# Placement of the shared-expert weight load (ws1) in the sync engine's instruction stream of a cross-attention plus MoE kernel

A Trainium2 kernel in raw Bass, reviewed for correctness before it was run.

## The reference

~~~python
import numpy as np
import jax
import jax.numpy as jnp
def _softmax(x, axis=-1):
    return jax.nn.softmax(x, axis=axis)
def _gelu(x):
    return jax.nn.gelu(x, approximate=True)
def _silu(x):
    return jax.nn.silu(x)
def _sigmoid(x):
    return jax.nn.sigmoid(x)
def _layernorm(x, axis=-1, eps=1e-05):
    m = jnp.mean(x, axis=axis, keepdims=True)
    v = jnp.var(x, axis=axis, keepdims=True)
    return (x - m) / jnp.sqrt(v + eps)
def _scatter_add(tgt, idx, src, axis=0):
    return tgt.at[idx].add(src)
def _segment_sum(src, seg, n):
    return jax.ops.segment_sum(src, seg, n)
kernel_name = 'mk_xattn_ffn_d1_seqx_r4_6858bc'
def setup_inputs(seed: int=0):
    np.random.seed(seed)
    _w = jnp.asarray
    def _rec_inputs():
        import jax
        import jax.numpy as jnp
        _rk = jax.random.key(seed)
        x = -0.0002928 + 1 * jax.random.normal(jax.random.fold_in(_rk, 1), (8, 256, 256), jnp.float32)
        _lenS = 256 - jax.random.randint(jax.random.fold_in(_rk, 7), (8,), 0, max(1, 256 // 4) + 1, jnp.int32)
        _lenS2 = 120 - jax.random.randint(jax.random.fold_in(_rk, 8), (8,), 0, max(1, 120 // 4) + 1, jnp.int32)
        _ctx_1024P = jax.random.normal(jax.random.fold_in(_rk, 11), (8, 16, 256), jnp.float32)
        _ctx_1024c = jax.random.dirichlet(jax.random.fold_in(_rk, 511), 0.3 * jnp.ones((16,), jnp.float32), (8, 120))
        _ctx_1024t = jnp.einsum('bsk,bkd->bsd', _ctx_1024c, _ctx_1024P)
        _ctx_1024t = _ctx_1024t * jax.lax.rsqrt(jnp.mean(jnp.square(_ctx_1024t)) + 1e-12) * 0.953939
        ctx_1024 = -1.39393e-06 + 0.999914 * (_ctx_1024t + 0.3 * jax.random.normal(jax.random.fold_in(_rk, 611), (8, 120, 256), jnp.float32))
        _validS = jnp.arange(256)[None, :] < _lenS[:, None]
        _validS2 = jnp.arange(120)[None, :] < _lenS2[:, None]
        _causal = jnp.tril(jnp.ones((256, 256), dtype=bool))
        mask_BxSxS2_bk1 = jnp.broadcast_to(_validS2[:, None, :], (8, 256, 120))
        return (x, ctx_1024, mask_BxSxS2_bk1)
    x, ctx_1024, mask_BxSxS2_bk1 = _rec_inputs()
    def _L0_xattn_setup():
        import jax, jax.numpy as jnp
        import numpy as np
        B, T, C = (2, 512, 256)
        H, DQK, DV = (16, 64, 64)
        def _split_heads(x, d):
            b, t, _ = x.shape
            return x.reshape(b, t, H, d).transpose(0, 2, 1, 3)
        key = jax.random.key(seed)
        ks = jax.random.split(key, 8)
        s = 0.03
        Q = jax.random.normal(ks[0], (B, T, C), jnp.float32)
        K = jax.random.normal(ks[1], (B, T, C), jnp.float32)
        V = jax.random.normal(ks[2], (B, T, C), jnp.float32)
        mask = jnp.broadcast_to(jnp.triu(jnp.ones((T, T), bool), 1), (B, T, T))
        Wq = jax.random.normal(ks[3], (C, H * DQK), jnp.float32) * s
        Wk = jax.random.normal(ks[4], (C, H * DQK), jnp.float32) * s
        Wv = jax.random.normal(ks[5], (C, H * DV), jnp.float32) * s
        Wo = jax.random.normal(ks[6], (H * DV, C), jnp.float32) * s
        bq = jnp.zeros((H * DQK,), jnp.float32)
        bk = jnp.zeros((H * DQK,), jnp.float32)
        bv = jnp.zeros((H * DV,), jnp.float32)
        bo = jnp.zeros((C,), jnp.float32)
        return {'Q': Q, 'K': K, 'V': V, 'mask': mask, 'Wq': Wq, 'bq': bq, 'Wk': Wk, 'bk': bk, 'Wv': Wv, 'bv': bv, 'Wo': Wo, 'bo': bo}
    _L0_xattn_all = _L0_xattn_setup()
    _L0_xattn_in = {k: v for k, v in _L0_xattn_all.items() if k in ('Wq', 'bq', 'Wk', 'bk', 'Wv', 'bv', 'Wo', 'bo')}
    del _L0_xattn_all
    def _L0_ffn_setup():
        import jax, jax.numpy as jnp
        import numpy as np
        B, S, H = (2, 512, 256)
        F = 1024
        E = 8
        TOP_K = 2
        SHARED_SCALE = 0.1
        EPS = 1e-09
        def _moe_forward(x3, Wg, W1, b1, W2, b2, Ws1, bs1, Ws2, bs2):
            b, s, h = x3.shape
            x = x3.reshape(-1, h)
            T = x.shape[0]
            logits = x @ Wg
            probs = jax.nn.softmax(logits, axis=-1)
            vals, idx = jax.lax.top_k(probs, TOP_K)
            weights = vals / (jnp.sum(vals, axis=-1, keepdims=True) + EPS)
            cw = jnp.zeros((T, E), dtype=x.dtype).at[jnp.arange(T)[:, None], idx].set(weights)
            hpre = jnp.einsum('th,ehf->tef', x, W1) + b1
            act = jax.nn.silu(hpre)
            y = jnp.einsum('tef,efh->teh', act, W2) + b2
            out = jnp.einsum('te,teh->th', cw, y)
            shared = jax.nn.silu(x @ Ws1 + bs1) @ Ws2 + bs2
            out = out + SHARED_SCALE * shared
            return out.reshape(b, s, h)
        key = jax.random.key(seed)
        ks = jax.random.split(key, 10)
        sc = 0.02
        return {'hidden_states': jax.random.normal(ks[0], (B, S, H), dtype=jnp.float32), 'Wg': jax.random.normal(ks[1], (H, E), dtype=jnp.float32) * sc, 'W1': jax.random.normal(ks[2], (E, H, F), dtype=jnp.float32) * sc, 'b1': jnp.zeros((E, F), dtype=jnp.float32), 'W2': jax.random.normal(ks[3], (E, F, H), dtype=jnp.float32) * sc, 'b2': jnp.zeros((E, H), dtype=jnp.float32), 'Ws1': jax.random.normal(ks[4], (H, F), dtype=jnp.float32) * sc, 'bs1': jnp.zeros((F,), dtype=jnp.float32), 'Ws2': jax.random.normal(ks[5], (F, H), dtype=jnp.float32) * sc, 'bs2': jnp.zeros((H,), dtype=jnp.float32)}
    _L0_ffn_all = _L0_ffn_setup()
    _L0_ffn_in = {k: v for k, v in _L0_ffn_all.items() if k in ('Wg', 'W1', 'b1', 'W2', 'b2', 'Ws1', 'bs1', 'Ws2', 'bs2')}
    del _L0_ffn_all
    return {'x': x, 'ctx_1024': ctx_1024, 'mask_BxSxS2_bk1': mask_BxSxS2_bk1, 'L0_xattn_Wq': _L0_xattn_in['Wq'], 'L0_xattn_bq': _L0_xattn_in['bq'], 'L0_xattn_Wk': _L0_xattn_in['Wk'], 'L0_xattn_bk': _L0_xattn_in['bk'], 'L0_xattn_Wv': _L0_xattn_in['Wv'], 'L0_xattn_bv': _L0_xattn_in['bv'], 'L0_xattn_Wo': _L0_xattn_in['Wo'], 'L0_xattn_bo': _L0_xattn_in['bo'], 'L0_ffn_Wg': _L0_ffn_in['Wg'], 'L0_ffn_W1': _L0_ffn_in['W1'], 'L0_ffn_b1': _L0_ffn_in['b1'], 'L0_ffn_W2': _L0_ffn_in['W2'], 'L0_ffn_b2': _L0_ffn_in['b2'], 'L0_ffn_Ws1': _L0_ffn_in['Ws1'], 'L0_ffn_bs1': _L0_ffn_in['bs1'], 'L0_ffn_Ws2': _L0_ffn_in['Ws2'], 'L0_ffn_bs2': _L0_ffn_in['bs2']}
def reference(x, ctx_1024, mask_BxSxS2_bk1, L0_xattn_Wq, L0_xattn_bq, L0_xattn_Wk, L0_xattn_bk, L0_xattn_Wv, L0_xattn_bv, L0_xattn_Wo, L0_xattn_bo, L0_ffn_Wg, L0_ffn_W1, L0_ffn_b1, L0_ffn_W2, L0_ffn_b2, L0_ffn_Ws1, L0_ffn_bs1, L0_ffn_Ws2, L0_ffn_bs2):
    import jax
    import jax.numpy as jnp
    def _L0_xattn_ref(Q, K, V, mask, Wq, bq, Wk, bk, Wv, bv, Wo, bo):
        import jax, jax.numpy as jnp
        import numpy as np
        B, T, C = (2, 512, 256)
        H, DQK, DV = (16, 64, 64)
        def _split_heads(x, d):
            b, t, _ = x.shape
            return x.reshape(b, t, H, d).transpose(0, 2, 1, 3)
        q = _split_heads(Q @ Wq + bq, DQK)
        k = _split_heads(K @ Wk + bk, DQK)
        v = _split_heads(V @ Wv + bv, DV)
        scores = jnp.einsum('bhqd,bhkd->bhqk', q, k) / jnp.sqrt(jnp.float32(DQK))
        scores = jnp.where(mask[:, None, :, :], -jnp.inf, scores)
        weights = jax.nn.softmax(scores, axis=-1)
        attn = jnp.einsum('bhqk,bhkd->bhqd', weights, v)
        out = attn.transpose(0, 2, 1, 3).reshape(Q.shape[0], Q.shape[1], H * DV)
        return out @ Wo + bo
    def _L0_ffn_ref(hidden_states, Wg, W1, b1, W2, b2, Ws1, bs1, Ws2, bs2):
        import jax, jax.numpy as jnp
        import numpy as np
        B, S, H = (2, 512, 256)
        F = 1024
        E = 8
        TOP_K = 2
        SHARED_SCALE = 0.1
        EPS = 1e-09
        def _moe_forward(x3, Wg, W1, b1, W2, b2, Ws1, bs1, Ws2, bs2):
            b, s, h = x3.shape
            x = x3.reshape(-1, h)
            T = x.shape[0]
            logits = x @ Wg
            probs = jax.nn.softmax(logits, axis=-1)
            vals, idx = jax.lax.top_k(probs, TOP_K)
            weights = vals / (jnp.sum(vals, axis=-1, keepdims=True) + EPS)
            cw = jnp.zeros((T, E), dtype=x.dtype).at[jnp.arange(T)[:, None], idx].set(weights)
            hpre = jnp.einsum('th,ehf->tef', x, W1) + b1
            act = jax.nn.silu(hpre)
            y = jnp.einsum('tef,efh->teh', act, W2) + b2
            out = jnp.einsum('te,teh->th', cw, y)
            shared = jax.nn.silu(x @ Ws1 + bs1) @ Ws2 + bs2
            out = out + SHARED_SCALE * shared
            return out.reshape(b, s, h)
        return _moe_forward(hidden_states, Wg, W1, b1, W2, b2, Ws1, bs1, Ws2, bs2)
    x = x + _L0_xattn_ref(_layernorm(x, axis=-1), ctx_1024, ctx_1024, mask_BxSxS2_bk1, L0_xattn_Wq, L0_xattn_bq, L0_xattn_Wk, L0_xattn_bk, L0_xattn_Wv, L0_xattn_bv, L0_xattn_Wo, L0_xattn_bo)
    x = x + _L0_ffn_ref(_layernorm(x, axis=-1), L0_ffn_Wg, L0_ffn_W1, L0_ffn_b1, L0_ffn_W2, L0_ffn_b2, L0_ffn_Ws1, L0_ffn_bs1, L0_ffn_Ws2, L0_ffn_bs2)
    return x
_drawn_inputs = setup_inputs
def setup_inputs(seed=0):
    import zlib
    import numpy as np
    out = dict(_drawn_inputs(seed))
    spreads = {'L0_xattn_bq': (0.0, 0.61),
     'L0_xattn_bk': (0.0, 0.8),
     'L0_xattn_bv': (0.0, 0.1),
     'L0_xattn_bo': (0.0, 0.1),
     'L0_ffn_b1': (0.0, 0.334),
     'L0_ffn_b2': (0.0, 0.1),
     'L0_ffn_bs1': (0.0, 0.8),
     'L0_ffn_bs2': (0.0, 0.8)}
    factors = {'L0_ffn_Ws1': 5.721, 'L0_ffn_Ws2': 5.41}
    for name, (base, spread) in spreads.items():
        noise = np.random.default_rng([zlib.crc32(name.encode()), seed]).standard_normal(out[name].shape)
        drawn = base * np.exp(spread * noise) if base else spread * noise
        out[name] = jnp.asarray(drawn.astype(out[name].dtype))
    for name, factor in factors.items():
        out[name] = (out[name] * factor).astype(out[name].dtype)
    return out
~~~

## The kernel before

This version deadlocked:

~~~text
DeadlockException: Deadlock detected!
simulate(): machine quiescent with 35 timeline(s) still parked — deadlock:
  core 0 I-1867: parked on SemWait { wait: SyncWait { sync_type: semaphore, id: 139, ant_name: Some("ex"), wait_mode: sem_ge_imm, wait_value: Some(55), wait_reg: None }, receive_overhead_ns: 7 }
  core 0 I-1869: parked on DeviceAcquire { device: Engine { engine: DVE, component: WAIT_STAGE }, role: OTHER, parts: DeviceParts { mask: 65535, mode: 0 } }
  core 0 I-1871: parked on DeviceAcquire { device: Engine { engine: DVE, component: WAIT_STAGE }, role: OTHER, parts: DeviceParts { mask: 65535, mode: 0 } }
  core 0 I-1873: parked on DeviceAcquire { device: Engine { engine: DVE, component: WAIT_STAGE }, role: OTHER, parts: DeviceParts { mask: 65535, mode: 0 } }
  core 0 I-262: parked on SemWait { wait: SyncWait { sync_type: semaphore, id: 191, ant_name: Some("p_hi"), wait_mode: sem_ge_imm, wait_value: Some(30), wait_reg: None }, receive_overhead_ns: 0 }
  core 0 I-4569: parked on SemWait { wait: SyncWait { sync_type: semaphore, id: 159, ant_name: Some("ws1_in"), wait_mode: sem_ge_imm, wait_value: Some(16), wait_reg: None }, receive_overhead_ns: 8 }
  core 0 I-4571: parked on DeviceAcquire { device: Engine { engine: Activation, component: WAIT_STAGE }, role: OTHER, parts: DeviceParts { mask: 65535, mode: 0 } }
  core 0 I-4573: parked on DeviceAcquire { device: Engine { engine: Activation, component: WAIT_STAGE }, role: OTHER, parts: DeviceParts { mask: 65535, mode: 0 } }
[cut]
~~~

Parts that the change does not touch are left out, as marked.

~~~python
import concourse.bass as bass
from concourse import mybir
from contextlib import ExitStack
F32 = mybir.dt.float32
F32R = mybir.dt.float32r
BF16 = mybir.dt.bfloat16
I32 = mybir.dt.int32
U32 = mybir.dt.uint32
U8 = mybir.dt.uint8
ALU = mybir.AluOpType
ACT = mybir.ActivationFunctionType
AX = mybir.AxisListType
def xattn_moe_kernel(nc, x, ctx_in, mask, wq, bq, wk, bk, wv, bv, wo, bo,
                     wg, w1, b1, w2, b2, ws1, bs1, ws2, bs2, out):
    B, S, C = x.shape
    SK = ctx_in.shape[1]
    HD = wq.shape[1]
    D = 64
    P = 128
    KC = C // P
    PAIRS = HD // P
    TILES = B * S // P
    GB = 2
    G = B // GB
    GT = TILES // G
    QT = S // P
    GW = GT * P
    N = G * PAIRS
    EPS = 1e-5
    SHARED = 0.1
    SCALE = D ** -0.5
    NE = wg.shape[1]
    F = w1.shape[2]
    NF = F // P
    TE = TILES * NE
    NBLK = 2 * TILES + NE - 1
    NOBODY = B * S
    ROW = C + 9
    MASKED = -1e30
    U = 4
    XU = 6
    WCOLS = KC * HD
    HALF = HD // 2
    NBIAS = 3 * PAIRS + NF + NE * NF
    es = ExitStack()
    with es:
        def sem(name):
            return es.enter_context(nc.semaphore(name))
        def sb(name, shape, dt, stack=es):
            return stack.enter_context(nc.sbuf_tensor(name, shape, dt))
# ... lines 51 to 64 left out
        w.close()
        wv_raw, _wv = sb("wv_raw", [P, WCOLS], F32), sb("wv_rest", [P, WCOLS], F32)
        wk_raw, _wk = sb("wk_raw", [P, WCOLS], F32), sb("wk_rest", [P, WCOLS], F32)
        wq_raw, w1b1 = sb("wq_raw", [P, WCOLS], F32), sb("w1b1", [P, WCOLS], F32)
        wo_raw, w1b3 = sb("wo_raw", [P, WCOLS], F32), sb("w1b3", [P, WCOLS], F32)
        aT_hi = sb("aT_hi", [P, PAIRS, GW], F32R)
        aT_lo = sb("aT_lo", [P, PAIRS, GW], F32R)
        xT_hi = sb("xT_hi", [P, KC, GW], F32R)
        xT_lo = sb("xT_lo", [P, KC, GW], F32R)
        xg = sb("xg", [P, GT, C], F32)
        bias_t = sb("bias_t", [P, NBIAS], F32)
        brows = sb("brows", [NBIAS, P], F32)
        bo_bc = sb("bo_bc", [P, C], F32)
        bs2_bc = sb("bs2_bc", [P, C], F32)
        padrow = sb("padrow", [P, ROW], F32)
        startsi = sb("startsi", [P, NE], I32)
        ebi = sb("ebi", [P, 2, NBLK], I32)
        lg = sb("lg", [P, TILES, NE], F32)
        wg_raw = sb("wg_raw", [P, KC, NE], F32)
        wg_hi = sb("wg_hi", [P, KC, NE], F32R)
        wg_lo = sb("wg_lo", [P, KC, NE], F32R)
        stats = sb("stats", [P, GT, 6], F32)
        mv = sb("mv", [P, GT, 2], F32)
        rstd = sb("rstd", [P, GT], F32)
        fence = sb("fence", [P, 1], F32)
        vareps = sb("vareps", [P, GT], F32)
        mhalf = sb("mhalf", [P, GT], F32)
        epst = sb("epst", [P, GT], F32)
        nmax = sb("nmax", [P, 2, 2, GT], F32)
        ssum = sb("ssum", [P, 2, 2, GT], F32)
        rsum = sb("rsum", [P, 2, 2, GT], F32)
        below = sb("below", [P, P], BF16)
        onesb = sb("onesb", [P, P], BF16)
        iotas = sb("iotas", [P, NE + TILES + NBLK], I32)
        ones8 = sb("ones8", [P, NE], F32)
        reset = sb("reset", [P, NE, TILES], F32)
        CW = 512
        NPIECES = NE * NF * C // CW
        W2_AT = [{0: 0, 1: 0, 4: 0, 5: 0, 6: 0, 12: 2, 20: 2, 26: 2}.get(n, 0 if n > 27 else 2 if n % PAIRS in (0, 7) else 1) for n in range(N)]
        assert sum(W2_AT) == NPIECES
        w2s = nc.dram_tensor("w2s", (2 * NE * P, NF * C), F32, kind="Internal").ap()
        slots = nc.dram_tensor("slots", (NBLK * P, ROW), F32, kind="Internal").ap()
        z = ExitStack()
        zg_hi = sb("zg_hi", [P, G - 1, KC, GW], F32R, z)
        zg_lo = sb("zg_lo", [P, G - 1, KC, GW], F32R, z)
        a = ExitStack()
        ctxb = sb("ctxb", [SK, GB, C], F32, a)
        masku = sb("masku", [P, GT, SK], U8, a)
        maskb = sb("maskb", [P, GT, SK], BF16, a)
        cT_hi = sb("cT_hi", [P, KC, GB * SK], F32R, a)
        cT_lo = sb("cT_lo", [P, KC, GB * SK], F32R, a)
        vals = sb("vals", [SK, GB, HD], F32, a)
        qh = sb("qh", [P, 2, GW], F32, a)
        kh = sb("kh", [P, 2, GB * SK], F32, a)
        pT = sb("pT", [SK, 2, GT, P], F32, a)
        pr = sb("pr", [P, 2, 2, GT, SK], F32, a)
        a.close()
        z.close()
        zs = ExitStack()
        zs_front = sb("zs_front", [P, (2 * (G - 1) - 1) * KC * GW], F32, zs)
        praw = sb("praw", [P, 2, CW], F32, zs)
        zs.close()
        zm = ExitStack()
        hbT = sb("hbT", [P, 2, NF, P], F32, zm)
        b2_bc = sb("b2_bc", [P, NE, C], F32, zm)
        xsT = sb("xsT", [P, 2, KC, P], F32, zm)
        yb = sb("yb", [P, 2, C], F32, zm)
        yw = sb("yw", [P, 2, C], F32, zm)
        b1_col = sb("b1_col", [P, 2, NF], F32, zm)
        zrest = sb("zrest", [P, 2 * (G - 1) * KC * GW - 2 * NF * P - NE * C - 2 * KC * P - 4 * C - 2 * NF], F32, zm)
        am = ExitStack()
        xs = sb("xs", [P, XU, ROW], F32, am)
        rt = {n: sb("rt_" + n, [P, TILES, NE], F32, am) for n in ("d", "p", "eq", "oh1", "oh2", "p2", "tmp")}
        rm = {n: sb("rm_" + n, [P, TILES], F32, am) for n in ("m", "sum", "rs", "m1", "t1", "m2", "t2", "den", "rden", "w1", "w2", "p1", "p2")}
        assign = sb("assign", [P, NE, TILES], BF16, am)
        inc = sb("inc", [P, NE, TILES], F32, am)
        pos = sb("pos", [P, NE, TILES], F32, am)
        falling = sb("falling", [P, NE], F32, am)
        blockno = sb("blockno", [P, NBLK], F32, am)
        cnti = sb("cnti", [P, NE], I32, am)
        blocks = sb("blocks", [P, NE], F32, am)
        ends = sb("ends", [P, NE], F32, am)
        starts = sb("starts", [P, NE], F32, am)
        cmpb = sb("cmpb", [P, NBLK, NE - 1], F32, am)
        ebf = sb("ebf", [P, NBLK], F32, am)
        place = sb("place", [P, 2, TILES], I32, am)
        nop = sb("nop", [P, 1], F32, am)
        am.close()
        zm.close()
        ps = ExitStack()
        def pb(name):
            return ps.enter_context(nc.psum_tensor(name, [P, 512], F32))
        bank_q, bank_k, bank_m, bank_o = pb("bank_q"), pb("bank_k"), pb("bank_m"), pb("bank_o")
        bank_s = [pb("bank_s0"), pb("bank_s1")]
        bank_t = [pb("bank_t0"), pb("bank_t1")]
        ps.close()
        bank_d = [bank_q, bank_k, bank_t[0], bank_t[1]]
        bank_h, bank_x, bank_y = bank_s, bank_o, bank_m
        names = """pad padded ve brow_in b_t biased bo_in bq_s xg_in mask_in ctx_in w_hi w_lo w_lo_pool wg_in wg_s bs2_in bs2_s const zeros iot
                   ln1 xbo xt ct xt_hi xt_lo ct_hi ct_lo vp v_act v_dve mb qk_q qk_k q_s k_s
                   sc mx ex rc nrm tp pt pv a_hi a_lo wo_d x2 ln2 dv_st dv_ag dv_rs
                   ztp z_hi z_lo lgt lgc xb2 ws1_in ws2_in ws1_hi ws1_lo ws2_hi ws2_lo hp silu h_hi h_lo_pool h_lo_dve yp ysum outst
                   rexp rdve rpre scat placed ebready b2in we_in we_ready xsT_p xsT_c g1 b1_c hsilu hh_hi_s hh_lo_s p_in0 p_in1 p_hi p_lo p_hi_out p_lo_out g2 yadd yw_s added nopped""".split()
        s = {n: sem(n) for n in names}
        wraw_in = [sem(f"wraw_in{i}") for i in range(7)]
        w1_in = [sem(f"w1_in{i}") for i in range(U)]
        xs_in = [sem(f"xs_in{i}") for i in range(XU)]
        x_v = x.rearrange("b (t p) c -> p (b t) c", p=P)
        m_v = mask.rearrange("b (t p) k -> p (b t) k", p=P)
        ctx_v = ctx_in.rearrange("b k c -> k b c")
        out_f = out.rearrange("b s c -> (b s) c")
        out_v = out.rearrange("b (t p) c -> p (b t) c", p=P)
        rows_v = lambda w: w.rearrange("(k p) n -> p k n", p=P)
        halves = lambda t, h: t[:, :].rearrange("p (k n) -> p k n", k=KC)[:, :, h * HALF:(h + 1) * HALF]
        PIECES = []
        for name, h in (("k", 0), ("q", 0), ("v", 0), ("v", 1), ("q", 1), ("k", 1)):
            src, homes = {"q": (wq, (wq_raw, wq_lo, wq_hi)), "k": (wk, (wk_raw, wk_lo, wk_hi)), "v": (wv, (wv_raw, wv_lo, wv_hi))}[name]
            PIECES.append((rows_v(src)[:, :, h * HALF:(h + 1) * HALF],) + tuple(halves(t, h) for t in homes))
        PIECES.append((rows_v(wo),) + tuple(t[:, :].rearrange("p (k n) -> p k n", n=C) for t in (wo_raw, wo_lo, wo_hi)))
        cols = lambda t, n: t[:, :].rearrange("p (k n) -> p k n", n=n)
        w1_home = [t[:, :].rearrange("p (k f) -> p k f", k=KC) for t in (wq_raw, w1b1, wo_raw, w1b3)]
        hT_hi, hT_lo = aT_hi, aT_lo
        w2_hi, w2_lo = (v[:, :, :].rearrange("p a n -> p (a n)").rearrange("p (r f c) -> p r f c", r=2, f=NF) for v in (aT_hi, aT_lo))
        ph, pl = zg_hi[:, G - 2, :, :], zg_lo[:, G - 2, :, :]
        NP = NF * C // CW
        w2_cols = lambda half, c: w2s[(half * NE + c // NP) * P:(half * NE + c // NP + 1) * P, c % NP * CW:(c % NP + 1) * CW]
        sh = xg[:, :, :].rearrange("p t c -> p (t c)").rearrange("p (r n) -> p r n", r=2)
        bqk = bias_t[:, 0:3 * PAIRS].rearrange("p (i a) -> p i a", i=3)
        bs1c = bias_t[:, 3 * PAIRS:3 * PAIRS + NF]
        b1_all = bias_t[:, 3 * PAIRS + NF:].rearrange("p (e f) -> p e f", e=NE)
        def x_banks(g):
            return bank_q, bank_k if g else bank_o
        def zT(lo, g):
            if g == G - 1:
                return xT_lo if lo else xT_hi
            return (zg_lo if lo else zg_hi)[:, g, :, :]
        def three(o, st, mo, first, last):
            nc.tensor.matmul(o, st(0), mo(0), start=first, stop=False)
            nc.tensor.matmul(o, st(0), mo(1), start=False, stop=False)
            return nc.tensor.matmul(o, st(1), mo(0), start=False, stop=last)
        def ln2_stat(g):
            return 2 * g + 2 if g < G - 1 else 2 * G - 1
        def ln1_stat(g):
            return 2 * g - 1 if g else 0
        def z_pairs(g):
            return (3, 4, 5) if g + 1 < G - 1 else (5, 6, 7)
        POOL_LO = NF + NF // 2
        def wait_h_lo(eng, n):
            if n < POOL_LO:
                eng.wait_ge(s["h_lo_pool"], n + 1)
            else:
                eng.wait_ge(s["h_lo_dve"], n - POOL_LO + 1)
        at_assign, at_exp = [], []
        with nc.Block() as block:
            @block.sync
            def _(sp):
                def load_piece(i):
                    src, raw, _, _ = PIECES[i]
                    sp.dma_start(raw, src).then_inc(wraw_in[i], 16)
                def load_expert(e):
                    for half, home in enumerate((w2_hi, w2_lo)):
                        sp.dma_start(home[:, e % 2, :, :].bitcast(F32), w2s[(half * NE + e) * P:(half * NE + e + 1) * P, :]
                                     .rearrange("p (f c) -> p f c", f=NF)).then_inc(s["we_in"], 16)
                def load_raw(c):
                    if c >= 2:
                        sp.wait_ge(s["p_lo_out"], 16 * (c - 1))
                    q = CW // C * (c % NP)
                    sp.dma_start(praw[:, c % 2, :].rearrange("p (k n) -> p k n", n=C),
                                 w2[c // NP].rearrange("(k p) n -> p k n", p=P)[:, q:q + CW // C, :]).then_inc(s[("p_in0", "p_in1")[c % 2]], 16)
                def store_halves(c):
                    sp.wait_ge(s["p_hi"], c + 1)
                    sp.dma_start(w2_cols(0, c), ph[:, c % 2, :].bitcast(F32)).then_inc(s["p_hi_out"], 16)
                    sp.wait_ge(s["p_lo"], c + 1)
                    sp.dma_start(w2_cols(1, c), pl[:, c % 2, :].bitcast(F32)).then_inc(s["p_lo_out"], 16)
                def store(g):
                    sp.wait_ge(s["ysum"], GT * (g + 1))
                    sp.dma_start(out_v[:, g * GT:(g + 1) * GT, :], xall[:, g * GT:(g + 1) * GT, :]).then_inc(s["outst"], 16)
                sp.dma_start(xg[:, :, :], x_v[:, 0:GT, :]).then_inc(s["xg_in"], 16)
                sp.dma_start(ctxb[:, :, :], ctx_v[:, 0:GB, :]).then_inc(s["ctx_in"], 16)
                for i in range(2):
                    load_piece(i)
                sp.dma_start(masku[:, :, :], m_v[:, 0:GT, :]).then_inc(s["mask_in"], 16)
                for i in range(2, 7):
                    load_piece(i)
                def next_group(g):
                    sp.wait_ge(s["mb"], g)
                    sp.dma_start(masku[:, :, :], m_v[:, g * GT:(g + 1) * GT, :]).then_inc(s["mask_in"], 16)
                    sp.wait_ge(s["xt"], g * KC)
                    sp.wait_ge(s["xbo"], 2 * g)
                    sp.dma_start(xg[:, :, :], x_v[:, g * GT:(g + 1) * GT, :]).then_inc(s["xg_in"], 16)
                    sp.wait_ge(s["ct"], g)
                    sp.dma_start(ctxb[:, :, :], ctx_v[:, g * GB:(g + 1) * GB, :]).then_inc(s["ctx_in"], 16)
                next_group(1)
                for c in range(2):
                    load_raw(c)
                sp.wait_ge(s["pad"], 2)
                sp.dma_start(slots.rearrange("(b p) n -> p b n", p=P), padrow[:, :].rearrange("p (a n) -> p a n", a=1)
                             .broadcast_to([P, NBLK, ROW])).then_inc(s["padded"], 16)
                for n in range(N):
                    for c in range(sum(W2_AT[:n]), sum(W2_AT[:n + 1])):
                        store_halves(c)
                        if c + 2 < NPIECES:
                            load_raw(c + 2)
                    if n % PAIRS == PAIRS - 1 and n // PAIRS + 2 < G:
                        next_group(n // PAIRS + 2)
                sp.wait_ge(s["vp"], 4 * G)
                sp.dma_start(cols(wv_raw, F), rows_v(ws1)).then_inc(s["ws1_in"], 16)
                sp.wait_ge(s["qk_k"], N)
                sp.dma_start(cols(wk_raw, C), rows_v(ws2)).then_inc(s["ws2_in"], 16)
                store(0)
                sp.wait_ge(s["ebready"], 1)
                for i in range(3):
                    e = sp.value_load(ebi[0:1, 0, i:i + 1], min_val=0, max_val=NE - 1)
                    sp.dma_start(w1_home[i], w1[bass.ds(e, 1), :, :].rearrange("a (k p) n -> p (a k) n", p=P)).then_inc(w1_in[i], 16)
                store(1)
                sp.wait_ge(s["hp"], 3 * NF)
                sp.dma_start(b2_bc[:, :, :], b2.rearrange("(a e) c -> a e c", a=1).broadcast_to([P, NE, C])).then_inc(s["b2in"], 16)
                store(2)
                sp.wait_ge(s["scat"], 2 * TILES * 16)
                for i in range(3):
                    sp.dma_start(xs[:, i, :], slots[i * P:(i + 1) * P, :]).then_inc(xs_in[i], 16)
                sp.wait_ge(s["yp"], G * GT)
                sp.wait_ge(s["p_hi_out"], 16 * NPIECES)
                sp.wait_ge(s["p_lo_out"], 16 * NPIECES)
                for e in range(2):
                    load_expert(e)
                store(3)
                for e in range(NE):
                    if e >= 2:
                        sp.wait_ge(s["g2"], 1 + sp.value_load(startsi[0:1, e - 1:e], min_val=0, max_val=NBLK))
                        load_expert(e)
                    sp.wait_ge(s["we_in"], 32 * (e + 1))
                    sp.sem_inc(s["we_ready"], 1)
                sp.wait_ge(s["outst"], 16 * G)
            @block.gpsimd
            def _(pool):
                pool.dma_start(bo_bc[:, :], bo.rearrange("(a n) -> a n", a=1).broadcast_to([P, C])).then_inc(s["bo_in"], 16)
                pool.dma_start(bs2_bc[:, :], bs2.rearrange("(a n) -> a n", a=1).broadcast_to([P, C])).then_inc(s["bs2_in"], 16)
                def rsqrt(stat):
                    pool.wait_ge(s["dv_ag"], stat * GT + GT)
                    nc.gpsimd.tensor_tensor(vareps[:, :], mv[:, :, 1], epst[:, :], ALU.add).then_inc(s["ve"], 1)
                    pool.wait_ge(s["ve"], stat + 1)
                    nc.gpsimd.tensor_tensor(rstd[:, :], vareps[:, :], mhalf[:, :], ALU.pow).then_inc(s["dv_rs"], 1)
                def add_row(dst, src, row, done):
                    nc.gpsimd.tensor_tensor(dst, src, row[:, :].rearrange("p (a c) -> p a c", a=1).broadcast_to([P, 2, C]),
                                            ALU.add).then_inc(s[done], 1)
                def add_bo(g, h):
                    add_row(xall[:, g * GT + 2 * h:g * GT + 2 * h + 2, :], xg[:, 2 * h:2 * h + 2, :], bo_bc, "xbo")
                def add_bs2(g, h):
                    pool.wait_ge(s["ln2"], GT * (g + 1))
                    xa = xall[:, g * GT + 2 * h:g * GT + 2 * h + 2, :]
                    add_row(xa, xa, bs2_bc, "xb2")
                def piece_lo(i, part=slice(None)):
                    pool.wait_ge(s["w_hi"], i + 1 + (part.start or 0) // 2)
                    raw, low, high = (v[:, part, :] for v in PIECES[i][1:])
                    nc.gpsimd.tensor_tensor(low, raw, high.bitcast(F32), ALU.subtract).then_inc(s["w_lo_pool"], 1)
                def scale(n):
                    for h in range(2):
                        pool.wait_ge(s["rc"], 2 * n + h + 1)
                        pt = pr[:, n % 2, h, :, :]
                        nc.gpsimd.tensor_tensor(pt, pt, rsum[:, n % 2, h, :].rearrange("p (t a) -> p t a", a=1).broadcast_to([P, GT, SK]),
                                                ALU.mult).then_inc(s["nrm"], 1)
                def split_piece(c):
                    pool.wait_ge(s[("p_in0", "p_in1")[c % 2]], 16 * (c // 2 + 1))
                    if c >= 2:
                        pool.wait_ge(s["p_hi_out"], 16 * (c - 1))
                    nc.gpsimd.tensor_copy(ph[:, c % 2, :], praw[:, c % 2, :]).then_inc(s["p_hi"], 1)
                    pool.wait_ge(s["p_hi"], c + 1)
                    nc.gpsimd.tensor_tensor(pl[:, c % 2, :], praw[:, c % 2, :], ph[:, c % 2, :].bitcast(F32), ALU.subtract).then_inc(s["p_lo"], 1)
                def shared_lo(name, raw, low, high, c):
                    pool.wait_ge(s[name + "_hi"], c + 1)
                    q = slice(c * 512, (c + 1) * 512)
                    nc.gpsimd.tensor_tensor(low[:, q], raw[:, q], high[:, q].bitcast(F32), ALU.subtract).then_inc(s[name + "_lo"], 1)
                nc.gpsimd.memset(mhalf[:, :], -0.5).then_inc(s["zeros"], 1)
                nc.gpsimd.memset(epst[:, :], EPS).then_inc(s["zeros"], 1)
                nc.gpsimd.memset(ident[:, :], 0.0).then_inc(s["zeros"], 1)
                nc.gpsimd.memset(identb[:, :], 0.0).then_inc(s["zeros"], 1)
                pool.wait_ge(s["zeros"], 4)
                for m in (ident, identb):
                    nc.gpsimd.affine_select(out=m[:, :], in_=m[:, :], compare_op=ALU.not_equal, fill=1.0, base=0,
                                            pattern=[[-1, P]], channel_multiplier=1).then_inc(s["const"], 1)
                rsqrt(0)
                piece_lo(0)
                pool.wait_ge(s["bo_in"], 16)
                pool.wait_ge(s["xg_in"], 16)
                for h in range(2):
                    add_bo(0, h)
                for i in (4, 5):
                    piece_lo(i)
                nc.gpsimd.iota(iotas[:, 0:NE], pattern=[[-1, NE]], base=NE, channel_multiplier=0).then_inc(s["iot"], 1)
                nc.gpsimd.iota(iotas[:, NE:NE + TILES], pattern=[[P, TILES]], base=0, channel_multiplier=1).then_inc(s["iot"], 1)
                nc.gpsimd.iota(iotas[:, NE + TILES:], pattern=[[1, NBLK]], base=0, channel_multiplier=0).then_inc(s["iot"], 1)
                nc.gpsimd.memset(onesb[:, :], 1.0).then_inc(s["iot"], 1)
                nc.gpsimd.memset(ones8[:, :], 1.0).then_inc(s["iot"], 1)
                nc.gpsimd.memset(reset[:, :, :], 1.0).then_inc(s["iot"], 1)
                nc.gpsimd.memset(padrow[:, :], 0.0).then_inc(s["pad"], 1)
                pool.wait_ge(s["iot"], 6)
                nc.gpsimd.affine_select(out=below[:, :], in_=onesb[:, :], compare_op=ALU.is_gt, fill=0.0, base=0,
                                        pattern=[[1, P]], channel_multiplier=-1).then_inc(s["iot"], 1)
                nc.gpsimd.memset(reset[:, :, 0:1], 0.0).then_inc(s["iot"], 1)
                pool.wait_ge(s["pad"], 1)
                nc.gpsimd.memset(padrow[:, C:C + 1].bitcast(I32), NOBODY).then_inc(s["pad"], 1)
                for n in range(N):
                    g, p = n // PAIRS, n % PAIRS
                    scale(n)
                    if n in (1, 4, 5, 6):
                        c = (1, 4, 5, 6).index(n)
                        piece_lo(6, slice(2 * c, 2 * c + 2))
                    if n == 2:
                        pool.wait_ge(s["bs2_s"], 1)
                    if g and p == 1:
                        rsqrt(ln2_stat(g - 1))
                    if g + 1 < G and p in (2, 3):
                        pool.wait_ge(s["xg_in"], 16 * (g + 2))
                        add_bo(g + 1, p - 2)
                    if g + 1 < G and p == 4:
                        rsqrt(ln1_stat(g + 1))
                    if g and p in ((5, 6) if g + 1 < G else (3, 4)):
                        add_bs2(g - 1, p - (5 if g + 1 < G else 3))
                    if g + 1 == G and 2 <= p < 6:
                        shared_lo("ws1", wv_raw, wv_lo, wv_hi, p - 2)
                    for c in range(sum(W2_AT[:n]), sum(W2_AT[:n + 1])):
                        split_piece(c)
                for c in range(4):
                    shared_lo("ws2", wk_raw, wk_lo, wk_hi, c)
                rsqrt(ln2_stat(G - 1))
                def hidden_lo(n):
                    pool.wait_ge(s["h_hi"], n + 1)
                    nc.gpsimd.tensor_tensor(hT_lo[:, n % NF, :], sh[:, n % 2, :], hT_hi[:, n % NF, :].bitcast(F32),
                                            ALU.subtract).then_inc(s["h_lo_pool"], 1)
                hidden_lo(0)
                hidden_lo(1)
                for h in range(2):
                    add_bs2(G - 1, h)
                for n in range(2, POOL_LO):
                    hidden_lo(n)
                pool.wait_ge(s["placed"], 1)
                pool.wait_ge(s["padded"], 16)
                for t in range(TILES):
                    for c in range(2):
                        nc.gpsimd.indirect_dma_start(
                            out=slots, out_offset=bass.IndirectOffsetOnAxis(ap=place[:, c, t:t + 1].bitcast(U32), axis=0),
                            in_=xrows[:, t, :], in_offset=None).then_inc(s["scat"], 16)
                nc.gpsimd.memset(nop[:, :], 0.0).then_inc(s["nopped"], 1)
                last_token = pool.to_reg(B * S - 1)
                pool.wait_ge(s["outst"], 16 * G)
                for i in range(NBLK):
                    pool.wait_ge(s["yw_s"], i + 1)
                    if i:
                        pool.wait_ge(s["added"], 16 * i)
                    pool.wait_ge(s["nopped"], i + 1)
                    nc.gpsimd.tensor_tensor(nop[:, :], nop[:, :], nop[:, :], ALU.add).then_inc(s["nopped"], 1)
                    nc.gpsimd.indirect_dma_start(
                        out=out_f, out_offset=bass.IndirectOffsetOnAxis(ap=xs[:, i % XU, C:C + 1].bitcast(U32), axis=0),
                        in_=yw[:, i % 2, :], in_offset=None, bounds_check=last_token, oob_is_err=False,
                        compute_op=ALU.add).then_inc(s["added"], 16)
                pool.wait_ge(s["added"], 16 * NBLK)
            @block.vector
            def _(dve):
                def sums(tile, tiles):
                    for t in tiles:
                        nc.vector.bn_stats(stats[:, t, :], tile(t)).then_inc(s["dv_st"], 1)
                def statistics(stat):
                    dve.wait_ge(s["dv_st"], stat * GT + GT)
                    nc.vector.memset(fence[:, :], 0.0)
                    for t in range(GT):
                        nc.vector.bn_aggr(mv[:, t, :], stats[:, t, :]).then_inc(s["dv_ag"], 1)
                def normalize(tile, done, stat, dst, tiles=range(GT)):
                    dve.wait_ge(s["dv_rs"], stat + 1)
                    for t in tiles:
                        nc.vector.tensor_scalar(dst(t), tile(t), mv[:, t, 0:1], rstd[:, t:t + 1],
                                                ALU.subtract, ALU.mult).then_inc(s[done], 1)
                def piece_lo(i):
                    dve.wait_ge(s["w_hi"], i + 1)
                    _, raw, low, high = PIECES[i]
                    nc.vector.tensor_tensor(low, raw, high.bitcast(F32), ALU.subtract).then_inc(s["w_lo"], 1)
                def add_mask(g):
                    if g:
                        dve.wait_ge(s["sc"], g * PAIRS)
                    dve.wait_ge(s["mask_in"], 16 * (g + 1))
                    nc.vector.tensor_scalar(maskb[:, :, :], masku[:, :, :],
                                            MASKED, None, ALU.mult).then_inc(s["mb"], 1)
                def x_turned(g):
                    for k in range(KC):
                        dve.wait_ge(s["xt_hi"], g * KC + k + 1)
                        nc.vector.tensor_tensor(xT_lo[:, k, :], x_banks(g)[k][:, :], xT_hi[:, k, :].bitcast(F32),
                                                ALU.subtract).then_inc(s["xt_lo"], 1)
                def c_turned(g):
                    dve.wait_ge(s["ct_hi"], g + 1)
                    nc.vector.tensor_tensor(cT_lo[:, :, :].rearrange("p k n -> p (k n)"), bank_m[:, 0:KC * GB * SK],
                                            cT_hi[:, :, :].bitcast(F32).rearrange("p k n -> p (k n)"),
                                            ALU.subtract).then_inc(s["ct_lo"], 1)
                def values(g, h):
                    dve.wait_ge(s["vp"], 4 * g + 2 * h + 2)
                    nc.vector.tensor_copy(vals[:, 1, h * 512:(h + 1) * 512], (bank_m if g else bank_o, bank_t[1])[h][0:SK, :]).then_inc(s["v_dve"], 1)
                def k_out(n):
                    dve.wait_ge(s["qk_k"], n + 1)
                    if n >= 2:
                        dve.wait_ge(s["sc"], n - 1)
                    nc.vector.tensor_scalar(kh[:, n % 2, :], bank_k[:, 0:GB * SK], bqk[:, 1, n % PAIRS:n % PAIRS + 1], None,
                                            ALU.add).then_inc(s["k_s"], 1)
                def maxima(n):
                    dve.wait_ge(s["sc"], n + 1)
                    for h in range(2):
                        sc = bank_s[h][:, 0:GT * SK].rearrange("p (t k) -> p t k", t=GT)
                        nc.vector.tensor_reduce(nmax[:, n % 2, h, :], sc, AX.X, ALU.max, negate=True).then_inc(s["mx"], 1)
                def reciprocals(n, h):
# ... lines 472 to 692 left out
            def _(act):
# ... lines 694 to 710 left out
                def values(g, h):
                    act.wait_ge(s["vp"], 4 * g + 2 * h + 1)
                    nc.scalar.activation(vals[:, 0, h * 512:(h + 1) * 512], (bank_m, bank_t[0])[h][0:SK, :], ACT.Copy).then_inc(s["v_act"], 1)
                def q_out(n):
# ... lines 715 to 755 left out
                for n in range(N):
# ... lines 757 to 785 left out
                    if g + 1 == G and 2 <= p < 6:
                        shared_hi("ws1", wv_raw, wv_hi, p - 2)
                a_hi(N - 2)
                logits_out(G - 2)
# ... lines 790 to 839 left out
            def _(pe):
# ... lines 841 to 862 left out
                def project_values(g, h, b):
# ... lines 864 to 869 left out
                    for k in range(KC):
                        last = three((bank_m if g or b == 0 else bank_o, bank_t[b])[h][0:SK, :],
                                     lambda lo: (cT_lo if lo else cT_hi)[:, k, b * SK:(b + 1) * SK],
                                     lambda lo: cols(wv_lo if lo else wv_hi, HD)[:, k, h * 512:(h + 1) * 512], k == 0, k == KC - 1)
                    last.then_inc(s["vp"], 1)
                def query(n):
                    g, p = n // PAIRS, n % PAIRS
# ... lines 877 to 882 left out
                    for k in range(KC):
                        if p == 0:
                            pe.wait_ge(s["xt_lo"], g * KC + k + 1)
                        last = three(bank_q[:, :], lambda lo: cols(wq_lo if lo else wq_hi, HD)[:, k, p * P:(p + 1) * P],
                                     lambda lo: (xT_lo if lo else xT_hi)[:, k, :], k == 0, k == KC - 1)
                    last.then_inc(s["qk_q"], 1)
                def key(n):
# ... lines 890 to 898 left out
                    for k in range(KC):
                        last = three(bank_k[:, 0:GB * SK], lambda lo: cols(wk_lo if lo else wk_hi, HD)[:, k, p * P:(p + 1) * P],
                                     lambda lo: (cT_lo if lo else cT_hi)[:, k, :], k == 0, k == KC - 1)
                    last.then_inc(s["qk_k"], 1)
# ... lines 903 to 947 left out
                def project_out(g):
# ... lines 949 to 953 left out
                    for h in range(2):
                        for t in range(2):
                            for p in range(PAIRS):
# ... lines 957 to 959 left out
                                last = three((bank_m, bank_o)[h][:, t * C:(t + 1) * C], lambda lo: (aT_lo if lo else aT_hi)[:, p, q],
                                             lambda lo: cols(wo_lo if lo else wo_hi, C)[:, p, :], p == 0, p == PAIRS - 1)
                        last.then_inc(s["wo_d"], 1)
                def z_turn(g, k, bank):
# ... lines 964 to 1023 left out
                def up(n):
# ... lines 1025 to 1030 left out
                    for k in range(KC):
                        last = three(bank_s[n % 2][:, :], lambda lo: cols(wv_lo if lo else wv_hi, F)[:, k, f * P:(f + 1) * P],
                                     lambda lo: zT(lo, g)[:, k, :], k == 0, k == KC - 1)
                    last.then_inc(s["hp"], 1)
                def down(g):
# ... lines 1036 to 1039 left out
                    for f in range(NF):
                        wait_h_lo(pe, g * NF + f)
                        for t in range(GT):
                            if g and f == 0:
                                pe.wait_ge(s["ysum"], GT * (g - 1) + t + 1)
                            last = three(bank_d[t][:, 0:C], lambda lo: (hT_lo if lo else hT_hi)[:, f, t * P:(t + 1) * P],
                                         lambda lo: cols(wk_lo if lo else wk_hi, C)[:, f, :], f == 0, f == NF - 1)
                            if f == NF - 1:
                                last.then_inc(s["yp"], 1)
# ... lines 1049 to 1108 left out
_INS = ['x', 'ctx_1024', 'mask_BxSxS2_bk1'] + ['L0_xattn_' + n for n in ('Wq', 'bq', 'Wk', 'bk', 'Wv', 'bv', 'Wo', 'bo')] \
    + ['L0_ffn_' + n for n in ('Wg', 'W1', 'b1', 'W2', 'b2', 'Ws1', 'bs1', 'Ws2', 'bs2')]
def kernel(**inputs):
# ... lines 1112 to 1117 left out
    for name in _INS:
        a = _np.ascontiguousarray(inputs[name])
        arrays[f"in_{name}"] = a
        args.append(nc.dram_tensor(f"in_{name}", a.shape, _mybir.dt.from_np(a.dtype), kind="ExternalInput").ap())
    shape = inputs['x'].shape
    out = nc.dram_tensor("out_dram", shape, _mybir.dt.float32, kind="ExternalOutput").ap()
# ... lines 1124 to 1127 left out
~~~

## The change

The first shared-expert matrix is loaded into the SBUF space of the value weights and split into high and low halves during the last attention group, so that the FFN can start as soon as attention ends. The change issues this load from inside the sync engine's pair loop, at the first pair of the last group, once all value projections have finished. ScalarE and GpSimd can then split the matrix chunk by chunk while the remaining w2 pieces still pass through the staging buffers.

~~~diff
--- before.py
+++ after.py
@@ -266,10 +266,11 @@
                         if c + 2 < NPIECES:
                             load_raw(c + 2)
                     if n % PAIRS == PAIRS - 1 and n // PAIRS + 2 < G:
                         next_group(n // PAIRS + 2)
-                sp.wait_ge(s["vp"], 4 * G)
-                sp.dma_start(cols(wv_raw, F), rows_v(ws1)).then_inc(s["ws1_in"], 16)
+                    if n == N - PAIRS:
+                        sp.wait_ge(s["vp"], 4 * G)
+                        sp.dma_start(cols(wv_raw, F), rows_v(ws1)).then_inc(s["ws1_in"], 16)
                 sp.wait_ge(s["qk_k"], N)
                 sp.dma_start(cols(wk_raw, C), rows_v(ws2)).then_inc(s["ws2_in"], 16)
                 store(0)
                 sp.wait_ge(s["ebready"], 1)
~~~

## The check

The check is the build for the chip, then a run in the instruction-level simulator with its race detector on. The run must end, and the outputs must be finite and agree with the reference within bounds. The ways it can end:

A. it passes
B. a data race: two accesses to the same memory (SBUF, PSUM or DRAM) that nothing orders, a PSUM bank conflict among them
C. a semaphore race: a wait that different increments can meet, or an increment or clear that is not ordered with a wait and can change what the wait sees
D. deadlock or hang: instructions wait on each other for ever, whether the build finds the cycle, the simulator stops, or the run times out
E. NaN or inf turns up in an output or on the way
F. wrong values: finite, but they differ from the reference by more than the check allows
G. a read of memory that was never written or still holds another tile's data, or an access out of bounds
H. the build refuses the kernel: no space, an operand or instruction that the hardware rules do not allow, or a check of the builder such as low-precision accumulation
I. the chip stops the program with an error

## The review, before the run

**Constants.** PAIRS=8, G=4, N=32, NPIECES=32. `W2_AT` sums to 4 by n=7, 15 by n=15 and 26 by n=23. Then n=24 handles pieces 26 and 27, n=25 handles 28, n=26 handles 29 and 30, and n=27 handles 31. The total is 32, so the assert holds.

**The old cycle.** Sync waited for `p_hi` >= 30, which is piece 29 at n=26. At n=26 GpSimd runs `shared_lo("ws1", ..., 0)` before `split_piece(29)`, and that waits for `ws1_hi`. ScalarE produces `ws1_hi` only after `ws1_in` >= 16. Sync issued that load only after the whole loop. The three parked waits shown match this.

**The new order.**
- At n=24 sync runs `store_halves(26)`, `load_raw(28)`, `store_halves(27)`, `load_raw(29)`. It then waits for `vp` >= 16 and issues ws1.
- While sync sits on `vp`, GpSimd at n=25 needs only load 28 and `p_hi_out` >= 16*27. Both are already issued.
- GpSimd at n=26 needs ws1 first. For piece 29 it then needs load 29 and `p_hi_out` >= 16*28, also already issued.
- Load 30 follows `store_halves(28)` at n=25, and load 31 follows `store_halves(29)`. Neither gates `vp`.
- After the loop, sync waits for `qk_k` >= 32 and loads ws2. GpSimd splits ws2 only after its own loop, so the cycle does not recur there.

**Least trusted place: when `vp` reaches 16.** It counts G*2*2 = 16 increments, so the number is reachable. The PE loop that calls `project_values` is not shown. If the last call (g=3, h=1) came after work that needs ScalarE past the end of n=26, the hang would return.
- Upper half of `vals` is reusable after pv(23).
- GpSimd's `rsqrt(ln2_stat(g - 1))` at p=1 needs the previous group's output projection, hence pv(23), by n=25.
- The old run left VectorE waiting for `ex` >= 55, which is pair 27. So the machine got through pair 26 without ws1.
- These facts make `vp`=16 before the stall very likely, but not proven.

**Inputs for group 3.** `next_group(3)` runs at n=15, before the new wait, so nothing that group 3's projections need is queued behind it.

**wv_raw, wv_lo, wv_hi.** Value matmuls read `wv_lo` and `wv_hi`. The load still sits behind `sp.wait_ge(s["vp"], 4 * G)`, and the increment is on the last matmul of each projection. The early splits that wrote these buffers precede those matmuls. ScalarE's writes follow `ws1_in` and GpSimd's follow `ws1_hi`. Issuing the load earlier drops no ordering.

**Staging buffers.** `praw` appears to lie on `pl`, that is `zg_lo[:, 2]`, which makes the low split in place. `load_raw(c)` waits for `p_lo_out` >= 16*(c-1), so the slot is stored before it is refilled. Group 2's z needs this space only from pair 5 of the last group on, n=29, after the last piece at n=27. The wait that protects that write is in hidden lines, unchanged.

**Semaphores.** `ws1_in` has one DMA and one target of 16. Among others, two waits share a count with another DMA that may be in flight. One is GpSimd's `p_hi_out` >= 16*(c-1), with store c-1 possibly issued. The other is `we_in` >= 32 after two experts are loaded. The Trainium skill's DMA page warns about such sharing. Neither is changed. The old run went through the first for many pieces with no reported race; the second lies beyond the point it reached.

**Rest.** Loop variable `n` is not shadowed. Shapes, dtypes and DMA patterns of the load are untouched. The numerics do not change. w2s is read only after `p_hi_out` and `p_lo_out` reach 16*32. The tail of the kernel was not reached by the old run, so some risk remains there.

Chances: A 0.68, B 0.07, C 0.05, D 0.12, E 0.01, F 0.04, G 0.01, H 0.01, I 0.01.

Forecast: A

## The result

The version failed with a semaphore race.

~~~text
SemaphoreRace: SP (I-344) waits for semaphore $180 we_in >= 32, which can be met by SP (I-337) (incremented it to 16), SP (I-338) (incremented it to 32) and also by SP (I-339) (incremented it to 48), SP (I-340) (incremented it to 64): on hardware the wait may pass after either.
~~~

## The repair

A later version passed the same check. Against the failing version:

~~~diff
--- before.py
+++ after.py
@@ -158,19 +158,19 @@
         bank_s = [pb("bank_s0"), pb("bank_s1")]
         bank_t = [pb("bank_t0"), pb("bank_t1")]
         ps.close()
         bank_d = [bank_q, bank_k, bank_t[0], bank_t[1]]
         bank_h, bank_x, bank_y = bank_s, bank_o, bank_m
         names = """pad padded ve brow_in b_t biased bo_in bq_s xg_in mask_in ctx_in w_hi w_lo w_lo_pool wg_in wg_s bs2_in bs2_s const zeros iot
                    ln1 xbo xt ct xt_hi xt_lo ct_hi ct_lo vp v_act v_dve mb qk_q qk_k q_s k_s
                    sc mx ex rc nrm tp pt pv a_hi a_lo wo_d x2 ln2 dv_st dv_ag dv_rs
                    ztp z_hi z_lo lgt lgc xb2 ws1_in ws2_in ws1_hi ws1_lo ws2_hi ws2_lo hp silu h_hi h_lo_pool h_lo_dve yp ysum outst
-                   rexp rdve rpre scat placed ebready b2in we_in we_ready xsT_p xsT_c g1 b1_c hsilu hh_hi_s hh_lo_s p_in0 p_in1 p_hi p_lo p_hi_out p_lo_out g2 yadd yw_s added nopped""".split()
+                   rexp rdve rpre scat placed ebready b2in we_in0 we_in1 we_ready xsT_p xsT_c g1 b1_c hsilu hh_hi_s hh_lo_s p_in0 p_in1 p_hi p_lo p_hi_out p_lo_out g2 yadd yw_s added nopped""".split()
         s = {n: sem(n) for n in names}
         wraw_in = [sem(f"wraw_in{i}") for i in range(7)]
         w1_in = [sem(f"w1_in{i}") for i in range(U)]
         xs_in = [sem(f"xs_in{i}") for i in range(XU)]
         x_v = x.rearrange("b (t p) c -> p (b t) c", p=P)
         m_v = mask.rearrange("b (t p) k -> p (b t) k", p=P)
         ctx_v = ctx_in.rearrange("b k c -> k b c")
         out_f = out.rearrange("b s c -> (b s) c")
         out_v = out.rearrange("b (t p) c -> p (b t) c", p=P)
@@ -218,19 +218,19 @@
         with nc.Block() as block:
             @block.sync
             def _(sp):
                 def load_piece(i):
                     src, raw, _, _ = PIECES[i]
                     sp.dma_start(raw, src).then_inc(wraw_in[i], 16)
                 def load_expert(e):
                     for half, home in enumerate((w2_hi, w2_lo)):
                         sp.dma_start(home[:, e % 2, :, :].bitcast(F32), w2s[(half * NE + e) * P:(half * NE + e + 1) * P, :]
-                                     .rearrange("p (f c) -> p f c", f=NF)).then_inc(s["we_in"], 16)
+                                     .rearrange("p (f c) -> p f c", f=NF)).then_inc(s[("we_in0", "we_in1")[e % 2]], 16)
                 def load_raw(c):
                     if c >= 2:
                         sp.wait_ge(s["p_lo_out"], 16 * (c - 1))
                     q = CW // C * (c % NP)
                     sp.dma_start(praw[:, c % 2, :].rearrange("p (k n) -> p k n", n=C),
                                  w2[c // NP].rearrange("(k p) n -> p k n", p=P)[:, q:q + CW // C, :]).then_inc(s[("p_in0", "p_in1")[c % 2]], 16)
                 def store_halves(c):
                     sp.wait_ge(s["p_hi"], c + 1)
                     sp.dma_start(w2_cols(0, c), ph[:, c % 2, :].bitcast(F32)).then_inc(s["p_hi_out"], 16)
@@ -288,19 +288,19 @@
                 sp.wait_ge(s["p_hi_out"], 16 * NPIECES)
                 sp.wait_ge(s["p_lo_out"], 16 * NPIECES)
                 for e in range(2):
                     load_expert(e)
                 store(3)
                 for e in range(NE):
                     if e >= 2:
                         sp.wait_ge(s["g2"], 1 + sp.value_load(startsi[0:1, e - 1:e], min_val=0, max_val=NBLK))
                         load_expert(e)
-                    sp.wait_ge(s["we_in"], 32 * (e + 1))
+                    sp.wait_ge(s[("we_in0", "we_in1")[e % 2]], 32 * (e // 2 + 1))
                     sp.sem_inc(s["we_ready"], 1)
                 sp.wait_ge(s["outst"], 16 * G)
             @block.gpsimd
             def _(pool):
                 pool.dma_start(bo_bc[:, :], bo.rearrange("(a n) -> a n", a=1).broadcast_to([P, C])).then_inc(s["bo_in"], 16)
                 pool.dma_start(bs2_bc[:, :], bs2.rearrange("(a n) -> a n", a=1).broadcast_to([P, C])).then_inc(s["bs2_in"], 16)
                 def rsqrt(stat):
                     pool.wait_ge(s["dv_ag"], stat * GT + GT)
                     nc.gpsimd.tensor_tensor(vareps[:, :], mv[:, :, 1], epst[:, :], ALU.add).then_inc(s["ve"], 1)
~~~

## Why

**The fault.** `load_expert(e)` issues two DMAs, one per half, and each ends in `.then_inc(s["we_in"], 16)`. Before its expert loop, sync runs

`for e in range(2): load_expert(e)`

with no wait on `we_in` between the two calls. Four DMAs can therefore be in flight on one count. After `store(3)`, trip e=0 of the expert loop waits `sp.wait_ge(s["we_in"], 32 * (e + 1))`, which is >= 32.

**The message, counted out.** Only e=0 gives the target 32. The four increments to 16, 32, 48 and 64 are, in issue order, expert 0 high (I-337), expert 0 low (I-338), expert 1 high (I-339) and expert 1 low (I-340). The wait I-344 is meant for the first two, but any 32 of the 64 increments satisfy it. The tool names both pairs of loads as able to meet the wait. `store(3)` waits on `ysum`, which orders neither pair of loads.

Trip e=0 is the only ambiguous one. At e=1 the target is 64, the whole total. From e=2 on, each load is issued after the previous full total has been waited for, so only its own two DMAs are outstanding.

**Relation to the change.** The moved ws1 load does not create the fault; the `we_in` lines are the same before and after. The earlier run stopped with a wait on `p_hi` >= 30, which sync executes inside its pair loop, long before these loads. Removing that deadlock let the check reach them. The passing version keeps the ws1 move.

**The repair.** It has three edits, and all belong together:
- The name list replaces `we_in` with `we_in0 we_in1`.
- `load_expert` increments `s[("we_in0", "we_in1")[e % 2]]`.
- The wait becomes `32 * (e // 2 + 1)` on the semaphore of the same parity.

At e=0, `we_in0` can receive only expert 0's 32 increments, so >= 32 means both halves landed. Expert 1 counts on `we_in1` alone. Expert 2 is loaded into slot 0 after sync has already waited for `we_in0` >= 32, so its target of 64 is again met only by its own two DMAs. The same holds up to e=7, where the target is 128. Two DMAs still share a count inside one expert, but the wait asks for their full sum. This is a cure, not a silencing of the check. No line of the repair is unrelated.

**What is not settled.** The consumers of `we_ready` lie in lines left out, so which instruction would have read a half-loaded expert is not shown. The run also does not say why the similar-looking GpSimd wait `p_hi_out` >= 16*(c-1) is accepted. The code does have sync wait for `p_lo_out` >= 16*(c-1) in `load_raw(c)` between the stores of pieces c-2 and c-1. No such wait stands between the two expert loads.

## On a chip

It can do harm on a chip: the Trainium skill's page "DMA: Bandwidth & Descriptors" says that a completion count is made of per-engine increments, and that two DMAs in flight on one semaphore let an early wait pass with stale data, as observed on trn2. Here, for example, eight engines finishing all four loads would give 32 while the other eight had delivered nothing of expert 0, and `we_ready` would then announce weights still partly old. Whether the timing would ever allow it in this kernel, with the `ysum` wait in between, is not shown.

## The review in hindsight

The review named the cause but chose another letter. It wrote that one shared count is "`we_in` >= 32 after two experts are loaded" and recalled the skill's warning about such sharing. It then set the suspicion aside with "Neither is changed" and "the second lies beyond the point it reached", giving C only 0.05.

The unchecked assumption was that code the change leaves alone carries little risk. The parent version had deadlocked inside the pair loop, so nothing that sync runs after that loop had been through the simulator in that run. The review did say under Rest that "some risk remains there", but it gave that unreached code too little weight.

The review told the two shared counts apart by whether the old run had reached them, not by what the code puts between the DMAs. For `p_hi_out`, `load_raw` puts a wait on `p_lo_out` between successive stores, except between the last two. For `we_in`, the lines `for e in range(2): load_expert(e)` issue all four DMAs with nothing between them. Listing the four increments against the target 32 shows the ambiguity without a run. The same kernel gives each buffer its own semaphore elsewhere, as in `xs_in[i]`, `w1_in[i]` and `("p_in0", "p_in1")[c % 2]`, which makes the single `we_in` stand out.

The rest stood up. The analysis of the old cycle, the reachability of `vp` = 16 and the trust in `p_hi_out` agree with the later version, which passed with those lines unchanged.

## What to carry to other kernels

When a change removes a deadlock, review everything after the old stopping point as untested code, because the earlier run vouches for none of it. For each DMA semaphore, add up all the increments, from the start of the count, that can arrive before a wait passes. If that total exceeds the wait's target, the wait may not tell which transfer landed. A semaphore for each buffer slot is one remedy; with it too, check that the full sum so far is waited for before the next load on the same semaphore is issued.
